# A change to a kernel

A Trainium2 kernel in Tile for eight cores. Each change is traced through the code before it is run; then its result is given, and at the end why.

## The inputs

From the reference program:

~~~python
kernel_name = 'mk_macaron_d1_jaxref_r8_a7a9cc'
~~~

The reference program's inputs, by name, type and shape, before any split over the cores:

~~~text
L0_attn_x: bfloat16 [8, 512, 128]
L0_attn_w_qkv: bfloat16 [192, 128]
L0_attn_w_proj: bfloat16 [128, 128]
L0_attn_q_gain: bfloat16 [16]
L0_ffn_router_w: bfloat16 [8, 128]
L0_ffn_rg: bfloat16 [8, 128, 512]
L0_ffn_ru: bfloat16 [8, 128, 512]
L0_ffn_rd: bfloat16 [8, 512, 128]
L0_ffn_sg: bfloat16 [128, 1024]
L0_ffn_su: bfloat16 [128, 1024]
L0_ffn_sd: bfloat16 [1024, 128]
~~~

## The kernel

This version passes the check below. Parts that the changes do not touch are left out, as marked.

~~~python
import contextlib
import itertools
import numpy as np
import ml_dtypes
import concourse.bass as bass
from concourse import mybir
AF = mybir.ActivationFunctionType
ALU = mybir.AluOpType
AX = mybir.AxisListType
BF = mybir.dt.bfloat16
F16 = mybir.dt.float16
F32 = mybir.dt.float32
I32 = mybir.dt.int32
EPS = float(np.finfo(np.float32).eps)
GRP = [list(range(8))]
W = 104
CAP = 640.0
OFF = 1000.0
ASC = 1.0 / 64
GMAX = 21.0
def input_shard_spec():
    return {"L0_attn_x": (("core_a", "core_b", "hbm"), None, None)}
def bc(ap, axis, n):
    u = ap.unsqueeze(axis)
    shape = list(u.shape)
    shape[axis] = n
    return u.to_broadcast(shape)
def kernel(tc, ins, outs):
    nc = tc.nc
    V, A, G, T, S = nc.vector, nc.scalar, nc.gpsimd, nc.tensor, nc.sync
# ... lines 31 to 34 left out
    c16 = np.concatenate([np.eye(128), ut, np.ones((128, 128)), np.tile(np.arange(W)[None] - OFF, (128, 1)), ut - 1.0,
                          np.tile(np.arange(128)[None], (128, 1)), tok, np.tile(128.0 * np.arange(6)[None], (128, 1)),
                          np.tile((np.arange(16) > 0)[None], (128, 1))], 1).astype(np.float16)
# ... lines 38 to 41 left out
    tie = np.tile((-1e-30 * np.arange(8))[None], (128, 1))
# ... lines 43 to 45 left out
    c32 = np.concatenate([np.eye(128), cs, tie, selh, np.tile(640.0 * np.arange(8)[None], (128, 1))], 1).astype(np.float32)
# ... lines 47 to 50 left out
    with tc.sbuf_pool(name="w", bufs=1) as wp, tc.sbuf_pool(name="a", bufs=1) as ap, tc.sbuf_pool(name="s", bufs=2) as sp:
      if True:
        x0 = wp.tile([128, 4, 128], BF, name="x0")
        vpid = V.partition_id()
        dum = wp.tile([128, 1], F32, name="dum")
# ... lines 56 to 59 left out
        k16 = wp.tile([128, NC16], F16, name="k16")
        A.dma_start(out=k16[:, 0:384], in_=c16_d[:, 0:384])
        A.dma_start(out=k16[:, 384:NC16], in_=c16_d[:, 384:NC16])
        rw = wp.tile([8, 128], BF, name="rw")
        S.dma_start(out=rw[:], in_=ins["L0_ffn_router_w"][:, :])
        k32 = wp.tile([128, 212], F32, name="k32")
        A.dma_start(out=k32[:], in_=c32_d[:, :])
        tw = wp.tile([64, 5, 128], BF, name="tw")
        S.dma_start(out=tw[:, 0:3, :], in_=ins["L0_attn_w_qkv"].rearrange("(k p) h -> p k h", p=64))
        S.dma_start(out=tw[:, 3:5, :], in_=ins["L0_attn_w_proj"].rearrange("(k p) h -> p k h", p=64))
        sg = wp.tile([128, 1024], BF, name="sg")
        su = wp.tile([128, 1024], BF, name="su")
        sd = wp.tile([128, 8, 128], BF, name="sd")
# ... lines 73 to 75 left out
        gain_b = wp.tile([128, 16], BF, name="gain_b")
        S.dma_start(out=gain_b[:], in_=ins["L0_attn_q_gain"][:].unsqueeze(0).to_broadcast([128, 16]))
        pid = S.partition_id()
        rmask = wp.tile([128, 16], F32, name="rmask")
        S.dma_start(out=rmask[:], in_=tri_d[bass.ds(pid, 1), :].to_broadcast([128, 16]))
        eg = wp.tile([128, 1, 512], BF, name="eg")
        eu = wp.tile([128, 1, 512], BF, name="eu")
        ed = wp.tile([128, 4, 128], BF, name="ed")
# ... lines 84 to 86 left out
        rg = wp.tile([128, 8, 512], BF, name="rg")
        ru = wp.tile([128, 8, 512], BF, name="ru")
        rd = wp.tile([128, 8, 4, 128], BF, name="rd")
        def load_experts():
            for e in range(8):
                S.dma_start(out=rg[:, e], in_=ins["L0_ffn_rg"][e])
                S.dma_start(out=ru[:, e], in_=ins["L0_ffn_ru"][e])
                S.dma_start(out=rd[:, e], in_=ins["L0_ffn_rd"][e].rearrange("(p c) h -> p c h", c=4))
# ... lines 95 to 99 left out
        thr, rst = k16[:, o + 320:o + 326], k16[:, o + 326:o + 342]
        id16, u16, one16, iot = k16[:, 0:128], k16[:, 128:256], k16[:, 256:384], k16[:, 384:384 + W]
        QX = [ap.tile([128, 4, 128], F16, name="Q%d" % i) for i in range(2)]
        KS = [ap.tile([128, 4, 128], F16, name="K%d" % i) for i in range(2)]
        for t in QX + KS:
            G.memset(t[:], 0.0)
        for s in range(2):
            G.memset(KS[s][:].rearrange("p i (g c) -> p i g c", g=4)[:, :, :, 9 * s + 8:9 * s + 9], 1.0)
        KT = [[ap.tile([128, 512], F16, name="KT%d%d" % (s, g)) for g in range(4)] for s in range(2)]
        for t in KT[0] + KT[1]:
            G.memset(t[:], 0.0)
        va = ap.tile([128, 4, 4, 9], F16, name="va")
        G.memset(va[:], 1.0)
        rwT = wp.tile([128, 8], F32, name="rwT")
        rwb = wp.tile([128, 8], BF, name="rwb")
        rsum = wp.tile([128, 8], F32, name="rsum")
        idb = wp.tile([128, 128], BF, name="idb")
        V.tensor_copy(idb[:], id16)
        oneb = wp.tile([128, 128], BF, name="oneb")
        V.tensor_copy(oneb[:], one16)
        with tc.psum_pool(name="pp0", bufs=1) as pp0:
            pr = pp0.tile([128, 8], BF, name="pr", tag="m")
# ... lines 122 to 124 left out
            ps = pp0.tile([128, 8], F32, name="ps", tag="m2")
            T.matmul(ps[:], lhsT=oneb[:], rhs=rwb[:], start=True, stop=True)
            V.tensor_copy(rsum[:], ps[:])
        def rsqrt(v, n, iters, nm):
            *_, y = rsqrt_steps(v, n, iters, nm)
            return y
        def rsqrt_steps(v, n, iters, nm):
            y = sp.tile([128, n], F32, name="ry" + nm, tag="ry%d" % n)
            t = sp.tile([128, n], F32, name="rt" + nm, tag="rt%d" % n)
            u = sp.tile([128, n], F32, name="ru" + nm, tag="ru%d" % n)
            V.tensor_scalar(t[:].bitcast(I32), v.bitcast(I32), 1, None, ALU.logical_shift_right)
            yield
            V.tensor_scalar(y[:].bitcast(I32), t[:].bitcast(I32), -1.0, float(0x5F3759DF), ALU.mult, ALU.add)
            V.tensor_scalar(u[:], v, -0.5, None, ALU.mult)
            yield
            for _ in range(iters):
# ... lines 141 to 147 left out
        epsb = wp.tile([128, 2], F32, name="epsb")
        G.memset(epsb[:, 0:1], EPS)
        G.memset(epsb[:, 1:2], 1e-5)
        def rsqrt_act(out, v, scale, col):
            A.activation(out, v, AF.Ln, scale=scale, bias=epsb[:, col:col + 1])
            A.activation(out, out, AF.Exp, scale=-0.5)
        mhalf = wp.tile([128, 4], F32, name="mhalf")
        G.memset(mhalf[:], -0.5)
        iot8 = wp.tile([128, W, 8], F16, name="iot8")
        G.tensor_copy(iot8[:], bc(iot, 2, 8))
        x1 = ap.tile([128, 4, 128], F32, name="x1")
        x2 = ap.tile([128, 4, 128], F32, name="x2")
        wTs = []
        QT = [ap.tile([128, 512], F16, name="QT%d" % X) for X in range(2)]
        gains = ap.tile([128, 16], F32, name="gains")
        gmi = ap.tile([128, 1], I32, name="gmi")
        def gain_steps():
            gm = ap.tile([128, 1], F32, name="gm")
            V.tensor_scalar(gains[:], gain_b[:], float(1.0 / np.sqrt(np.float32(8))), None, ALU.mult)
            V.tensor_reduce(gm[:], gain_b[:], axis=AX.X, op=ALU.max, apply_absolute_value=True)
            V.tensor_scalar(gm[:], gm[:], GMAX, None, ALU.is_gt)
            V.tensor_copy(gmi[:], gm[:])
        def query_transposes(a, pt):
            pq = pt([128, 2, 256], F16, "pqt")
            for X in range(2):
                for b in range(2):
                    T.transpose(pq[:, X, 128 * b:128 * b + 128], QX[X][:, 2 * a + b, :], id16)
            for X in range(2):
                (V.tensor_copy if a else A.copy)(QT[X][:, 256 * a:256 * a + 256], pq[:, X, :])
        def true_max(a, pt):
            for X in range(2):
                for g in range(4):
                    for s in range(2):
                        for i in (2 * a, 2 * a + 1):
                            n = 128 * i + 128
                            pf = pt([128, 512], F32, "pfb")
                            T.matmul(pf[:, 0:n], lhsT=QT[X][:, 128 * i:n], rhs=KT[s][g][:, 0:n], start=True, stop=True)
                            fb = sp.tile([128, 512], F32, name="fb", tag="fb")
                            V.tensor_copy(fb[:, 0:n], pf[:, 0:n])
                            G.affine_select(fb[:, n - 128:n], fb[:, n - 128:n], [[-1, 128]], ALU.is_ge, -1e30, base=0, channel_multiplier=1)
                            V.tensor_reduce(QX[X][:, i, 32 * g + 9 * s + 8:32 * g + 9 * s + 9], fb[:, 0:n], axis=AX.X, op=ALU.max, negate=True)
            query_transposes(a, pt)
        def prep(a, x, pt):
            r = slice(2 * a, 2 * a + 2)
            copy = A.copy
            def small(n, shape, dt=F32):
                return ap.tile(shape, dt, name="%s_%d" % (n, a))
            st, mv, rs = small("pst", [128, 2, 6]), small("pmv", [128, 2, 2]), small("prs", [128, 2])
            for b in range(2):
                V.bn_stats(st[:, b, :], x[:, 2 * a + b, :])
            for b in range(2):
                V.bn_aggr(mv[:, b, :], st[:, b, :])
            rsqrt_act(rs[:], mv[:, :, 1], 1.0, 1)
            yield
            h16 = small("ph16", [128, 2, 128], F16)
            if a:
                nb = small("pnb", [128, 2])
                G.tensor_tensor(nb[:], mv[:, :, 0], rs[:], ALU.mult)
                G.tensor_scalar(nb[:], nb[:], -1.0, None, ALU.mult)
                for b in range(2):
                    A.activation(h16[:, b, :], x[:, 2 * a + b, :], AF.Identity, bias=nb[:, b:b + 1], scale=rs[:, b:b + 1])
                yield
            ph = pt([128, 256], F16, "pha")
            for b in range(2):
                if a == 0:
                    V.tensor_scalar(h16[:, b, :], x[:, 2 * a + b, :], mv[:, b, 0:1], rs[:, b:b + 1], ALU.subtract, ALU.mult)
                T.transpose(ph[:, 128 * b:128 * b + 128], h16[:, b, :], id16)
            if a == 0:
                yield
            hT = small("phT", [128, 256], F16)
            copy(hT[:].rearrange("p (q b) -> p b q", b=2), ph[:].rearrange("p (b q) -> p b q", b=2))
            yield
            pq = pt([128, 2, 256], F32, "pqkv")
            for b in range(2):
                T.matmul(pq[:, b, 0:192], lhsT=hT[:, 128 * b:128 * b + 128], rhs=wTs[0][:, 0:192], start=True, stop=True)
            sq = small("psq", [128, 2, 160])
            A.activation(sq[:], pq[:, :, 0:160], AF.Square)
            kk = small("pkk", [128, 2, 4, 8])
            if a == 0:
                yield
            V.tensor_copy(kk[:], pq[:, :, 128:160].rearrange("p i (h d) -> p i h d", d=8))
            V.tensor_copy(va[:, r, :, 0:8], pq[:, :, 160:192].rearrange("p i (g d) -> p i g d", d=8))
            qv = pq[:, :, 0:128].rearrange("p i (h d) -> p i h d", d=8)
            if a:
                yield
            cs = cst[:, r]
            t1, t2 = small("pt1", [128, 2, 16, 8]), small("pt2", [128, 2, 16, 8])
            k1, k2 = small("pk1", [128, 2, 4, 8]), small("pk2", [128, 2, 4, 8])
            ss, rr_ = small("pss", [128, 40]), small("prr", [128, 40])
            V.tensor_tensor(t1[:], qv, bc(cs[:, :, 0:8], 2, 16), ALU.mult)
            V.tensor_reduce(ss[:], sq[:].rearrange("p i (h d) -> p (i h) d", d=8), axis=AX.X, op=ALU.add)
            rsqrt_act(rr_[:], ss[:], 1.0 / 8, 0)
            V.tensor_tensor(t2[:, :, :, 0:4], qv[:, :, :, 4:8], bc(cs[:, :, 8:12], 2, 16), ALU.mult)
            V.tensor_tensor(t2[:, :, :, 4:8], qv[:, :, :, 0:4], bc(cs[:, :, 12:16], 2, 16), ALU.mult)
            eng = G
            eng.tensor_tensor(k1[:], kk[:], bc(cs[:, :, 0:8], 2, 4), ALU.mult)
            eng.tensor_tensor(k2[:, :, :, 0:4], kk[:, :, :, 4:8], bc(cs[:, :, 8:12], 2, 4), ALU.mult)
            eng.tensor_tensor(k2[:, :, :, 4:8], kk[:, :, :, 0:4], bc(cs[:, :, 12:16], 2, 4), ALU.mult)
            eng.tensor_tensor(k1[:], k1[:], k2[:], ALU.add)
            yield
            rr = rr_[:].rearrange("p (i h) -> p i h", i=2)
            for s in range(2):
                dst = KS[s][:, r].rearrange("p i (g c) -> p i g c", g=4)[:, :, :, 9 * s:9 * s + 8]
                V.tensor_tensor(dst, k1[:], bc(rr[:, :, 16:20], 3, 8), ALU.mult)
            V.tensor_tensor(t1[:], t1[:], t2[:], ALU.add)
            V.tensor_tensor(rr[:, :, 0:16], rr[:, :, 0:16], bc(gains[:], 1, 2), ALU.mult)
            def assemble_q():
                for X in range(2):
                    for s in range(2):
                        dst = QX[X][:, r].rearrange("p i (g c) -> p i g c", g=4)[:, :, :, 9 * s:9 * s + 8]
                        rxs = rr[:, :, 0:16].rearrange("p i (g X s) -> p i g X s", X=2, s=2)[:, :, :, X, s]
                        src = t1[:].rearrange("p i (g X s) d -> p i g X s d", X=2, s=2)[:, :, :, X, s, :]
                        V.tensor_tensor(dst, src, bc(rxs, 3, 8), ALU.mult)
            if a:
                assemble_q()
                yield
            pk = pt([128, 2, 256], F16, "pkt")
            for s in range(2):
                for b in range(2):
                    T.transpose(pk[:, s, 128 * b:128 * b + 128], KS[s][:, 2 * a + b, :], id16)
            if a == 0:
                assemble_q()
            for g in range(4):
                for s in range(2):
                    (V.tensor_copy if a or g > 1 else A.copy)(KT[s][g][32 * g:32 * g + 32, 256 * a:256 * a + 256], pk[32 * g:32 * g + 32, s, :])
                if a and g == 1:
                    yield
                    query_transposes(a, pt)
            if a == 0:
                query_transposes(a, pt)
            yield
        i128r = wp.tile([128, 128, 8], F16, name="i128r")
        msk = wp.tile([128, 2, 128], BF, name="msk")
        w3 = tw[:].rearrange("p k (g c) -> p (k g) c", c=64)
        tab = ap.tile([64, 10, 64], F32, name="t_ab")
        tsc = ap.tile([64, 10], BF, name="t_sc")
        thp = ap.tile([64, 10], F32, name="t_thp")
        thn = ap.tile([64, 10], F32, name="t_thn")
        q1 = ap.tile([64, 10, 64], BF, name="t_q1")
        q2 = ap.tile([64, 10, 64], BF, name="t_q2")
        def tern_a():
            A.activation(tab[:], w3, AF.Abs)
        tsm = ap.tile([64, 10], F32, name="t_sm")
        def tern_b():
            V.tensor_reduce(tsm[:], tab[:], axis=AX.X, op=ALU.add)
        def tern_b2():
            V.tensor_scalar(tsc[:], tsm[:], 1.0 / 64, None, ALU.mult)
            V.tensor_scalar(tsc[:], tsc[:], float(np.float32(ml_dtypes.bfloat16(1e-8))), None, ALU.max)
            V.tensor_scalar(thp[:], tsc[:], 0.501953125, None, ALU.mult)
            V.tensor_scalar(thn[:], tsc[:], -0.501953125, None, ALU.mult)
        def tern_c(k):
            if k == 0:
                V.tensor_tensor(q1[:], w3, bc(thp[:], 2, 64), ALU.is_gt)
            else:
                V.tensor_tensor(q2[:], w3, bc(thn[:], 2, 64), ALU.is_lt)
        def tern_d():
            G.tensor_tensor(q1[:], q1[:], q2[:], ALU.subtract)
            G.tensor_tensor(q1[:], q1[:], bc(tsc[:], 2, 64), ALU.mult)
            G.tensor_tensor(q1[:], q1[:], w3, ALU.subtract)
            G.tensor_tensor(q1[:], q1[:], w3, ALU.add)
        def tern_e(pm):
            pt = pm.tile([128, 320], BF, name="t_pt", tag="m")
            q1v = q1[:].rearrange("p (k g) c -> p k (g c)", g=2)
            for k in range(5):
                T.transpose(pt[:, 64 * k:64 * k + 64], q1v[:, k, :], idb[0:64, 0:64])
            wT = wp.tile([128, 320], BF, name="wT")
            A.copy(wT[:], pt[:])
            return wT
        hd = nc.dram_tensor("hd", [8, 128, 1024], F16)
        ed_d = nc.dram_tensor("ed_d", [8, 5, 128, 128], F32)
        def gather(out, table, idx):
            G.indirect_dma_start(out=out, out_offset=None, in_=table, in_offset=bass.IndirectOffsetOnAxis(ap=idx, axis=0))
        preps = []
        alloc = {}
        def pt_(shape, dt, n):
            return alloc["pt"](shape, dt, n)
        def ffn_ep(x, y):
            with tc.psum_pool(name="epm", bufs=3) as pm, tc.psum_pool(name="epacc", bufs=1) as pacc, \
                    tc.psum_pool(name="epg", bufs=2) as pg, tc.psum_pool(name="epu", bufs=2) as pu:
                ET = mybir.EngineType
                alloc["pt"] = lambda shape, dt, n: pm.tile(shape, dt, name=n, tag="m")
                with tc.manual_schedule(engines={ET.PE, ET.Activation, ET.DVE, ET.Pool, ET.SP}):
                    ffn_ep_body(x, y, pg, pu, pacc, pm)
                big = nc.values_load(gmi[0:1, 0:1], min_val=0, max_val=1)
                with tc.If(big > 0):
                    true_max(0, pt_)
        def ffn_ep_body(x, y, pg, pu, pacc, pm):
            nm = "E"
            def small(n, shape, dt=F32):
                return sp.tile(shape, dt, name=n + nm, tag=n + nm, bufs=1)
            xT = sp.tile([128, 512], BF, name="xT" + nm, tag="xT", bufs=1)
            pt = pm.tile([128, 512], BF, name="pt" + nm, tag="m")
            for j in range(4):
                T.transpose(pt[:, 128 * j:128 * j + 128], x[:, j, :], idb[:])
            A.copy(xT[:], pt[:])
            tern_a()
            pl = pm.tile([128, 4, 8], F32, name="pl" + nm, tag="m")
            for j in range(4):
                T.matmul(pl[:, j, :], lhsT=xT[:, 128 * j:128 * j + 128], rhs=rwb[:], start=True, stop=True)
            st = small("st", [128, 4, 6])
            mv = small("mv", [128, 4, 2])
            for j in range(4):
                V.bn_stats(st[:, j, :], x[:, j, :])
            for j in range(4):
                V.bn_aggr(mv[:, j, :], st[:, j, :])
            vv = small("vv", [128, 8])
            V.tensor_scalar(vv[:, 0:4], mv[:, :, 1], 1e-5, None, ALU.add)
            V.tensor_scalar(vv[:, 4:8], mv[:, :, 1], 1.0 + EPS, EPS * 1e-5, ALU.mult, ALU.add)
            ms = small("ms", [128, 4, 8])
            V.tensor_tensor(ms[:], bc(mv[:, :, 0], 2, 8), bc(rsum[:], 1, 4), ALU.mult)
            steps = rsqrt_steps(vv[:], 8, 3, nm)
            next(steps)
            V.tensor_tensor(ms[:], bc(tieb, 1, 4), ms[:], ALU.subtract)
            next(steps)
            L = small("L", [128, 4, 8])
# ... lines 363 to 377 left out
            V.tensor_tensor(mk[:], L[:], bc(m2[:], 2, 8), ALU.is_ge)
            *_, rs = steps
            mall = small("mall", [128, 8, 32], F16)
            hx = small("hx", [128, 4, 2, 128], F16)
            with tc.collective(replica_groups=GRP, shared_outs=[mall[:], hd[:, :, :]], sems=2) as cc:
# ... lines 383 to 385 left out
                for j in range(4):
                    V.tensor_scalar(h32[:, j, :], x[:, j, :], mv[:, j, 0:1], rs[:, j:j + 1], ALU.subtract, ALU.mult)
                A.copy(hx[:, :, 0, :], h32[:])
                tern_b()
                V.tensor_tensor(hx[:, :, 1, :], h32[:], hx[:, :, 0, :], ALU.subtract)
                cc.wait_inc(rm, inc, acquire=[mall[:]])
                inc2 = cc.remote_dma_broadcast_einops(hd[:, :, :], hx[:].rearrange("p j k c -> p (j k c)"), remote_sem=rh, repeat="R p f -> S R p f")
# ... lines 393 to 395 left out
            for k in range(2):
                ph = pm.tile([128, 512], F16, name="ph%d" % k + nm, tag="m")
                for j in range(4):
                    T.transpose(ph[:, 128 * j:128 * j + 128], hx[:, j, k, :], id16)
                hTk = sp.tile([128, 512], F16, name="hT%d" % k + nm, tag="hT%d" % k, bufs=1)
                A.copy(hTk[:], ph[:])
                hT.append(hTk)
            def gate_up(i, gT, N, wg, wu, cw):
                pgt = pg.tile([128, 512], F32, name="g" + i + nm, tag="g")
                put = pu.tile([128, 512], F32, name="u" + i + nm, tag="u")
                for dst, w in ((pgt, wg), (put, wu)):
                    for c in range(cw):
                        for k in range(2):
                            T.matmul(dst[:, N * c:N * c + N], lhsT=w(c), rhs=gT[k], start=(k == 0), stop=(k == 1))
                return pgt, put
            def product(i, gu, act, eng):
                sl = sp.tile([128, 512], F32, name="sl" + i + nm, tag="sl")
                A.activation(sl[:], gu[0][:], AF.Silu)
                a32 = sp.tile([128, 512], F32, name="a32" + i + nm, tag="a32", bufs=6)
                V.tensor_tensor(a32[:], gu[1][:], sl[:], ALU.mult)
                def split():
                    A.copy(act[0], a32[:])
                    eng.tensor_tensor(act[1], a32[:], act[0], ALU.subtract)
                return split
            sgv, suv = (w[:].rearrange("p (m c) -> p c m", c=8) for w in (sg, su))
            acts = [sp.tile([128, 8, 512], BF, name="acts%d" % k + nm, tag="acts%d" % k, bufs=1) for k in range(2)]
            def shared_gu(c):
                return gate_up("s%d" % c, [h[:] for h in hT], 512, lambda _: sgv[:, c, :], lambda _: suv[:, c, :], 1)
            def shared_prod(c, gu, eng):
                return product("s%d" % c, gu, [acts[k][:, c, :] for k in range(2)], eng)
# ... lines 426 to 433 left out
            pr = pm.tile([128, 16, 2], F32, name="pr" + nm, tag="m")
            T.matmul(pr[:], lhsT=um1, rhs=bc(M2[:], 2, 2), start=True, stop=False, skip_group_check=True)
            T.matmul(pr[:, :, 1], lhsT=id16, rhs=me[:, :, 0], start=False, stop=False, skip_group_check=True)
            T.matmul(pr[:], lhsT=one16, rhs=bc(Ci[:], 2, 2), start=False, stop=True, skip_group_check=True)
            gu = shared_gu(0)
# ... lines 439 to 450 left out
            Bs = [sp.tile([128, 128, 8], F16, name="B%d" % q + nm, tag="B%d" % q, bufs=1) for q in range(4)]
            def onehot(q):
                V.tensor_tensor(Bs[q][:], i128r[:], bc(lo[:, 8 * q:8 * q + 8], 1, 128), ALU.is_equal)
            onehot(0)
            gd = small("gd", [128, 32, 5], F16)
            V.tensor_tensor(gd[:], ge[:, :, 0:5], ge[:, :, 1:6], ALU.subtract)
            AV = small("AV", [128, 32, 2, 5], F16)
            V.tensor_tensor(AV[:], bc(gd[:], 2, 2), bc(mt[:], 3, 5), ALU.mult)
            pi = pm.tile([128, 2, 5], F32, name="pi" + nm, tag="m")
# ... lines 460 to 464 left out
            acc = pacc.tile([128, 4, 128], F32, name="acc" + nm, tag="acc")
            def warm(n):
                for _ in range(n):
                    T.matmul(acc[:].rearrange("p j h -> p (j h)"), lhsT=id16, rhs=hT[0][:], start=True, stop=True, skip_group_check=True)
            gu2 = shared_gu(2)
            idx = small("idx", [128, 5], I32)
# ... lines 471 to 473 left out
            gx = [sp.tile([128, 256], F16, name="gx%d" % t, tag="gx%d" % t, bufs=1) for t in range(5)]
# ... lines 475 to 490 left out
            def stage_t(t):
                ph = pm.tile([128, 2, 128], F16, name="phg%d" % t + nm, tag="m")
                for k in range(2):
                    T.transpose(ph[:, k, :], gx[t][:, 128 * k:128 * k + 128], id16)
                gTs[t] = sp.tile([128, 2, 128], F16, name="gT%d" % t, tag="gT", bufs=3)
                V.tensor_copy(gTs[t][:], ph[:])
            def stage_g(t):
                gus[t] = gate_up("e%d" % t, [gTs[t][:, k, :] for k in range(2)], 128, lambda c: egv[:, c, :], lambda c: euv[:, c, :], 4)
            def stage_p(t):
                acs[t] = [sp.tile([128, 4, 128], BF, name="ace%d%d" % (k, t), tag="ac%d" % k, bufs=3) for k in range(2)]
                splits[t] = product("e%d" % t, gus[t], [a[:].rearrange("p c t -> p (c t)") for a in acs[t]], V)
            def stage_e(t):
                pe = pm.tile([128, 128], F32, name="pe%d" % t + nm, tag="m")
                for k in range(2):
                    for c in range(4):
                        T.matmul(pe[:], lhsT=acs[t][k][:, c, :], rhs=ed[:, c, :], start=(c == 0 and k == 0), stop=(c == 3 and k == 1))
                A.copy(eo[:, t, :], pe[:])
            def shared_down(c):
                for j in range(4):
                    for k in range(2):
                        T.matmul(acc[:, j, :], lhsT=acts[k][:, c, 128 * j:128 * j + 128], rhs=sd[:, c, :], start=(c == 0 and j == 0 and k == 0), stop=(c == 7 and k == 1), skip_group_check=True)
            with tc.collective(replica_groups=GRP, shared_outs=[ed_d[:, :, :, :]], sems=5) as cc:
                incs = []
                def send(t0, t1):
                    incs.append(cc.remote_dma_broadcast_einops(ed_d[:, t0:t1], eo[:, t0:t1, :], remote_sem=cc.sems[len(incs)], repeat="R p t f -> S R t p f", exact_deps=True))
# ... lines 516 to 523 left out
                pf = pm.tile([128, 4, 8], F32, name="pf" + nm, tag="m")
                full = pf[:].rearrange("p (a b) e -> p a b e", a=2)
                mk4 = mk[:].rearrange("p (a b) e -> p a b e", b=2)
                for b in range(2):
                    T.matmul(full, lhsT=u16, rhs=bc(mk4[:, :, b, :], 2, 2), start=(b == 0), stop=False, skip_group_check=True)
                T.matmul(full[:, :, 1, :], lhsT=id16, rhs=mk4[:, :, 0, :], start=False, stop=False, skip_group_check=True)
                for b in range(2):
                    T.matmul(full[:, 1, :, :], lhsT=one16, rhs=bc(mk4[:, 0, b, :], 1, 2), start=False, stop=False, skip_group_check=True)
# ... lines 532 to 568 left out
                eq2 = small("eq2", [128, 4, 8])
                V.tensor_tensor(eq2[:], mk[:], eq[:], ALU.subtract)
                V.tensor_tensor(vs[:, :, 0, :], val[:], eq[:], ALU.mult)
                V.tensor_tensor(vs[:, :, 1, :], val[:], eq2[:], ALU.mult)
# ... lines 573 to 594 left out
            rb = [sp.tile([128, 128], F32, name="rb%d" % i, tag="rb%d" % i, bufs=1) for i in range(8)]
# ... lines 596 to 610 left out
            def combine(a):
                for k, dst in ((0, ys), (1, y)):
                    for j in (2 * a, 2 * a + 1):
                        V.scalar_tensor_tensor(dst[:, j, :], rb[2 * j + k][:], w12[:, j, k:k + 1], ys[:, j, :], ALU.mult, ALU.add)
            def shared_half(a):
                V.scalar_tensor_tensor(ys[:, 2 * a:2 * a + 2, :], acc[:, 2 * a:2 * a + 2, :], 0.5, x[:, 2 * a:2 * a + 2, :], ALU.mult, ALU.add)
# ... lines 617 to 633 left out
        def attn_ffn(x):
            ET = mybir.EngineType
# ... lines 636 to 638 left out
            def small(n, shape, dt=F32):
                return ap.tile(shape, dt, name=n + nm)
# ... lines 641 to 649 left out
            STt = sp.tile([128, 2, 2, 8, 128], F16, name="STg", tag="acts1", bufs=1)
            ST = [STt[0:W, a] for a in range(2)]
            oh = [[small("oh%d%d" % (a, b), [128, W, 8], F16) for b in range(2)] for a in range(2)]
            ohw = [[sp.tile([128, 8, W], F16, name="ohw%d%d" % (a, b), tag="a32", bufs=6) for b in range(2)] for a in range(2)]
            ev = [small("ev%d" % a, [W, 8, 128], F16) for a in range(2)]
            x3 = [small("x3%d" % a, [128, 256], BF) for a in range(2)]
            evt = sp.tile([128, 2, 8, 256], BF, name="every", tag="acts0", bufs=1)
# ... lines 657 to 661 left out
            with tc.psum_pool(name="tacc", bufs=1) as pacc, tc.psum_pool(name="tm", bufs=1) as pm:
                yp = [pacc.tile([128, 2, 16, 9], F32, name="yp%d" % a, tag="acc%d" % a) for a in range(2)]
                counts, rks = {}, {}
                def gather_in(a, f, ohs, tag):
                    pd = (pm if tag in ("m", "n") else pacc).tile([128, 4, W], F32, name="pd", tag=tag)
                    for b in range(2):
                        T.matmul(pd[:], lhsT=hs[a][:, b, :], rhs=ohs[b][:, :, 4 * f:4 * f + 4].rearrange("p c e -> p e c"), start=(b == 0), stop=(b == 1))
                    return pd
                def transp(a, b, ohs, tag):
                    pw = (pm if tag in ("m", "n") else pacc).tile([128, 8, 128], F16, name="pw", tag=tag)
                    for e in range(8):
                        T.transpose(pw[0:W, e, :], ohs[b][:, e, :], id16)
                    return pw
                def chain(a, tags):
# ... lines 676 to 678 left out
                    def pt(shape, dt, n):
                        k[0] += 1
                        tag = tags[k[0] % len(tags)]
                        return (pm if tag in ("m", "n") else pacc).tile(shape, dt, name="%s%d" % (n, a), tag=tag)
                    rc = ap.tile([128, 2, 16], F32, name="rc%d" % a)
                    V.reciprocal(rc[:], yp[a][:, :, :, 8])
                    yn = ap.tile([128, 2, 128], F16, name="yn%d" % a)
# ... lines 686 to 691 left out
                    yT = ap.tile([128, 256], F16, name="yT%d" % a)
                    copy(yT[:], py[:])
                    ysq = ap.tile([128, 256], F16, name="ysq%d" % a)
                    if a:
                        A.activation(ysq[:], py[:], AF.Square)
                    else:
                        V.tensor_tensor(ysq[:], yT[:], yT[:], ALU.mult)
                    yield
                    pp = pt([128, 258], F32, "pp")
                    yv = yT[:].rearrange("p (q b) -> p b q", b=2)
                    sv = ysq[:].rearrange("p (q b) -> p b q", b=2)
# ... lines 703 to 706 left out
                    v2 = ap.tile([128, 2], F32, name="v2%d" % a)
                    V.tensor_scalar(v2[:], pp[:, 256:258], 1.0 / 128, EPS, ALU.mult, ALU.add)
                    ry = ap.tile([128, 2], F32, name="ry%d" % a)
                    G.tensor_tensor(ry[:], v2[:], mhalf[:, 0:2], ALU.pow)
                    yield
                    st = ap.tile([128, 2, 6], F32, name="st%d" % a)
                    xc = ap.tile([128, 2, 128], F32, name="xc%d" % a)
                    vv = ap.tile([128, 2], F32, name="vv%d" % a)
                    rs = ap.tile([128, 2], F32, name="rs%d" % a)
                    nmean = ap.tile([128, 2], F32, name="nmean%d" % a)
                    for b in range(2):
                        j = 2 * a + b
                        V.scalar_tensor_tensor(x2[:, j, :], pp[:, 128 * b:128 * b + 128], ry[:, b:b + 1], x[:, j, :], ALU.mult, ALU.add)
                        if a:
                            V.bn_stats(st[:, b, :], x2[:, j, :])
                            V.bn_aggr(mv[:, j, :], st[:, b, :])
                            V.tensor_scalar(nmean[:, b:b + 1], mv[:, j, 0:1], -1.0, None, ALU.mult)
                    if a == 0:
                        for b in range(2):
                            V.bn_stats(st[:, b, :], x2[:, 2 * a + b, :])
                        yield
                        for b in range(2):
                            V.bn_aggr(mv[:, 2 * a + b, :], st[:, b, :])
                    V.tensor_scalar(vv[:], mv[:, r, 1], 1e-5, None, ALU.add)
                    if a:
                        yield
                    G.tensor_tensor(rs[:], vv[:], mhalf[:, 0:2], ALU.pow)
                    for b in range(2):
                        if a:
                            A.activation(xc[:, b, :], x2[:, 2 * a + b, :], AF.Identity, bias=nmean[:, b:b + 1])
                        else:
                            V.tensor_scalar(xc[:, b, :], x2[:, 2 * a + b, :], mv[:, 2 * a + b, 0:1], None, ALU.subtract)
                        if a and b == 0:
                            yield
                    yield
                    px = pt([128, 256], F32, "px")
                    for b in range(2):
                        T.transpose(px[:, 128 * b:128 * b + 128], xc[:, b, :], id32)
                    xcT = ap.tile([128, 256], F32, name="xcT%d" % a)
                    copy(xcT[:], px[:])
                    for b in range(2):
                        if a:
                            A.activation(hs[a][:, b, :], xc[:, b, :], AF.Identity, scale=rs[:, b:b + 1])
                        else:
                            V.tensor_scalar(hs[a][:, b, :], xc[:, b, :], rs[:, b:b + 1], None, ALU.mult)
                    yield
                    pl = pt([128, 2, 8], F32, "pl")
                    for b in range(2):
                        T.matmul(pl[:, b, :], lhsT=xcT[:, 128 * b:128 * b + 128], rhs=rwT[:], start=True, stop=True)
# ... lines 756 to 759 left out
                    V.tensor_tensor(eq[:, r], L[:, r], bc(m1[:, r], 2, 8), ALU.is_equal)
                    ph = pt([128, 256], F16, "ph")
                    for b in range(2):
                        T.transpose(ph[:, 128 * b:128 * b + 128], hs[a][:, b, :], id16)
                    copy(hT[a], ph[:])
                    yield
                    if a == 0:
                        yield
                    pk = pt([128, 24], F32, "pk")
                    lrk = pk[:, 0:16].rearrange("p (b e) -> p b e", b=2)
                    for b in range(2):
                        T.matmul(lrk, lhsT=u16, rhs=bc(mk[:, 2 * a + b, :], 1, 2), start=(b == 0), stop=False, skip_group_check=True)
                    T.matmul(lrk[:, 1, :], lhsT=id16, rhs=mk[:, 2 * a, :], start=False, stop=True, skip_group_check=True)
                    for b in range(2):
                        T.matmul(pk[:, 16:24], lhsT=one16, rhs=mk[:, 2 * a + b, :], start=(b == 0), stop=(b == 1), skip_group_check=True)
                    rk = rks[a] = ap.tile([128, 2, 8], F16, name="rk%d" % a)
                    V.scalar_tensor_tensor(rk[:], mk[:, r], -OFF, lrk, ALU.mult, ALU.add)
                    V.tensor_copy(lr[:, a, :], pk[:])
                    if a:
                        V.tensor_tensor(cnt[:], lr[:, 0, 16:24], lr[:, 1, 16:24], ALU.add)
# ... lines 780 to 791 left out
                    for f in range(2):
                        pd = gather_in(a, f, oh[a], tags[f % len(tags)])
                        (V.tensor_copy if f else copy)(hg[a][:, 4 * f:4 * f + 4, :], pd[:])
                        yield
                def units_of(a):
                    for gp in range(2):
                        kt = 2 * a + 1
                        yield a, gp, [(X, s, kt, 128 * kt, 128, True) for X in range(2) for s in range(2)]
                        for kt in range(2 * a, -1, -1):
                            for X in range(2):
                                yield a, gp, [(X, s, kt, 256 * a, 256, kt == 2 * a) for s in range(2)]
                started = [False, False]
                def scores(psc, a, gp, pieces):
                    sc = psc.tile([128, 2, 512], F32, name="sc", tag="gu")
                    for gi in range(2):
                        g, o = 2 * gp + gi, 0
                        for X, s, kt, q0, N, diag in pieces:
                            T.matmul(sc[:, gi, o:o + N], lhsT=KT[s][g][:, 128 * kt:128 * kt + 128], rhs=QT[X][:, q0:q0 + N], start=True, stop=True)
                            o += N
                    return sc
                def expo(sc, a, gp, pieces):
                    P = sp.tile([128, 2, 512], BF, name="P", tag="P", bufs=5)
                    A.activation(P[:], sc[:], AF.Exp)
                    return P
                def masks(P, a, gp, pieces):
                    o = 0
                    for i, (X, s, kt, q0, N, diag) in enumerate(pieces):
                        blk = P[:, :, o:o + 128]
                        if diag and i % 2:
                            G.affine_select(blk, blk, [[0, 2], [1, 128]], ALU.is_ge, 0.0, base=0, channel_multiplier=-1)
                        elif diag:
                            V.tensor_tensor(blk, blk, msk[:], ALU.mult)
                        o += N
                def values(P, a, gp, pieces):
                    for gi in range(2):
                        g, o = 2 * gp + gi, 0
                        for X, s, kt, q0, N, diag in pieces:
                            for c in range(N // 128):
                                b = (q0 // 128 + c) % 2
                                T.matmul(yp[a][:, b, 4 * g + 2 * X + s, :], lhsT=P[:, gi, o:o + 128], rhs=va[:, kt, g, :], start=not started[a], stop=(kt == 0), skip_group_check=True)
                                started[a] = True
                                o += 128
                sgv, suv = (w[:].rearrange("p (m c) -> p c m", c=8) for w in (sg, su))
                def hidden(pg, pu, rhs, N, wg, wu, between, pool, after, tag="actg"):
                    pgt = pg.tile([128, 512], F32, name="g" + nm, tag="g")
                    put = pu.tile([128, 512], F32, name="u" + nm, tag="u")
# ... lines 838 to 841 left out
                    sl = sp.tile([128, 512], F16, name="sl" + nm, tag="slg", bufs=3)
# ... lines 843 to 845 left out
                    act = sp.tile([128, 512], F16, name="act" + nm, tag=tag, bufs=6 if tag == "actg" else 2)
                    if pool:
                        ups = sp.tile([128, 512], F16, name="ups" + nm, tag="upsg", bufs=3)
                        A.activation(ups[:, 0:n], put[:, 0:n], AF.Copy, scale=ASC)
                        G.tensor_tensor(act[:, 0:n], ups[:, 0:n], sl[:, 0:n], ALU.mult)
                    else:
                        V.scalar_tensor_tensor(act[:, 0:n], put[:, 0:n], ASC, sl[:, 0:n], ALU.mult, ALU.mult)
                    if after:
                        between()
                    return act
                def expert_hidden(pg, pu, e, rhs, between, pool, after, tag="actg"):
                    rgv, ruv = (w[:, e].rearrange("p (m c) -> p c m", c=4) for w in (rg, ru))
                    return hidden(pg, pu, rhs, W, [rgv[:, c, :] for c in range(4)], [ruv[:, c, :] for c in range(4)], between, pool, after, tag)
                def expert_down(pe, e, act):
                    for c in range(4):
                        T.matmul(pe[0:W, e % 4, :], lhsT=act[:, W * c:W * c + W], rhs=rd[:, e, c, :], start=(c == 0), stop=(c == 3), skip_group_check=True)
                acc = [None, None]
                def first(a):
                    if acc[a] is None:
                        acc[a] = pacc.tile([128, 2, 128], F32, name="acc%d" % a + nm, tag="acc%d" % a)
                        return True
                    return False
                pes = {}
                def up(pg, pu, a, u, between, pool, after):
                    if u < 4:
                        return hidden(pg, pu, hT[a], 256, [sgv[:, 2 * u + i, :] for i in range(2)], [suv[:, 2 * u + i, :] for i in range(2)], between, pool, after)
                    return expert_hidden(pg, pu, u - 4, hg[a][:, u - 4, :], between, pool, after)
                def down(a, u, act):
# ... lines 874 to 880 left out
                    if e % 4 == 0:
                        pes[a] = pm.tile([128, 4, 128], F32, name="pe%d" % a, tag="n")
                    expert_down(pes[a], e, act)
                    if e % 4 == 3:
                        A.copy(ev[a][:, e - 3:e + 1, :], pes[a][0:W])
                def scatter(a, es=range(8), bs=range(2)):
                    for e in es:
                        for b in bs:
                            st_ = first(a)
                            T.matmul(acc[a][:, b, :], lhsT=ST[a][:, b, e, :], rhs=ev[a][:, e, :], start=st_, stop=(e == 7), skip_group_check=True)
                def finish_half(a):
                    V.scalar_tensor_tensor(x3[a][:].rearrange("p (b h) -> p b h", b=2), acc[a][:], 0.5 / ASC, x2[:, 2 * a:2 * a + 2, :], ALU.mult, ALU.add)
                    send(a)
                def weights():
                    vv2 = small("vv2", [128, 4])
                    V.tensor_scalar(vv2[:], mv[:, :, 1], 1.0 + EPS, EPS * 1e-5, ALU.mult, ALU.add)
                    rs2 = small("rs2", [128, 4])
                    G.tensor_tensor(rs2[:], vv2[:], mhalf[:], ALU.pow)
                    dd = small("dd", [128, 4])
                    V.tensor_tensor(dd[:], m2, m1, ALU.subtract)
                    yield
                    V.tensor_tensor(dd[:], dd[:], rs2[:], ALU.mult)
                    counts["cc"].wait_inc(counts["cc"].sems[0], 16, acquire=[call[:]])
                    counts["cm"].__exit__(None, None, None)
                    cm = small("cm", [128, 8, 8])
                    V.tensor_tensor(cm[:], call[:].rearrange("p r e -> p e r"), bc(rmask[:, 0:8], 1, 8), ALU.mult)
# ... lines 907 to 914 left out
                    V.scalar_tensor_tensor(wa[:], fv, CAP, eq[:], ALU.is_lt, ALU.mult)
                    V.tensor_scalar(wb[:], wb[:], 0.5, None, ALU.mult)
                    V.tensor_tensor(wa[:], wb[:], wa[:], ALU.subtract)
                    yield
                    th = small("th", [128, 4])
                    A.activation(th[:], dd[:], AF.Tanh, scale=0.5)
                    V.tensor_tensor(wa[:], wa[:], bc(th[:], 2, 8), ALU.mult)
                    V.tensor_tensor(wv[:], wa[:], wb[:], ALU.add)
                    yield
                    yield
                    for a in range(2):
                        for b in range(2):
                            (G if a else V).tensor_tensor(ohw[a][b][:], oh[a][b][:].rearrange("p c e -> p e c"), bc(wv[:, 2 * a + b, :], 2, W), ALU.mult)
                    yield
                    yield
# ... lines 930 to 939 left out
                def send(a):
                    with tc.collective(replica_groups=GRP, shared_outs=[every[a]], sems=1) as cc:
                        (recv,) = cc.sems
                        cc.remote_dma_broadcast_einops(every[a], x3[a][:], remote_sem=recv, repeat="R p f -> S p R f")
                        cc.wait_inc(recv, 16, acquire=[every[a]])
                    S.dma_start(out=out_d.rearrange("r (a p b) h -> a p r (b h)", a=2, b=2)[a], in_=every[a])
                def step(g):
                    return next(g, "end") is None
                def overflow(pg, pu):
                    acc2 = pacc.tile([128, 512], F32, name="acc2", tag="acc1")
                    wo = sp.tile([128, 4, 8], F16, name="wo", tag="wo")
# ... lines 951 to 953 left out
                    pw = pm.tile([8, 4, 128], F16, name="pwo", tag="m")
                    for j in range(4):
                        T.transpose(pw[:, j, :], wo[:, j, :], id16)
                    wt = sp.tile([8, 512], F16, name="wto", tag="wto")
                    V.tensor_copy(wt[:], pw[:].rearrange("p j c -> p (j c)"))
                    for e in range(8):
                        pb = pm.tile([128, 512], F32, name="pbo", tag="m")
                        T.matmul(pb[:], lhsT=id16[0:8, e:e + 1].to_broadcast([8, 128]), rhs=wt[:], start=True, stop=True)
                        rgv, ruv = (w[:, e].rearrange("p (m c) -> p c m", c=4) for w in (rg, ru))
                        for c in range(4):
                            act = hidden(pg, pu, hTa[:], 512, [rgv[:, c, :]], [ruv[:, c, :]], lambda: None, False, False, "act2")
                            V.tensor_tensor(act[:], act[:], pb[:], ALU.mult)
                            T.matmul(acc2[:], lhsT=rd[:, e, c, :], rhs=act[:], start=(e + c == 0), stop=(e + c == 10), skip_group_check=True)
                    o32 = sp.tile([128, 512], F32, name="o32", tag="fb")
                    V.tensor_scalar(o32[:], acc2[:], 0.5 / ASC, None, ALU.mult)
                    po = pm.tile([128, 512], F32, name="po", tag="m")
                    for j in range(4):
# ... lines 971 to 974 left out
                alloc["pt"] = lambda shape, dt, n: pm.tile(shape, dt, name=n, tag=next(turn))
                with contextlib.ExitStack() as region:
                    region.enter_context(tc.manual_schedule(engines=man))
                    with tc.psum_pool(name="psc", bufs=2) as psc:
                        units = list(units_of(0)) + list(units_of(1))
                        sc = scores(psc, *units[0])
                        late = []
                        for n, u in enumerate(units):
                            P = expo(sc, *u)
                            if n + 1 < len(units):
                                sc = scores(psc, *units[n + 1])
                            if n >= 8:
                                step(c0)
                            masks(P, *u)
                            if n < 5:
                                step(preps[0])
                            if n == 0:
                                step(preps[0])
                            if n == 4:
                                region.close()
                                big = nc.values_load(gmi[0:1, 0:1], min_val=0, max_val=1)
                                with tc.If(big > 0):
                                    true_max(1, pt_)
                                region.enter_context(tc.manual_schedule(engines=man))
                            late.append((P,) + u)
                            if len(late) > 2:
                                values(*late.pop(0))
                    A.preload_act_table_set("silu_and_others")
                    with tc.psum_pool(name="tpg", bufs=2) as pg, tc.psum_pool(name="tpu", bufs=2) as pu:
                        queue = []
                        wg = weights()
                        def between(n):
                            if n == 5:
                                step(c0)
                            if n != 3:
                                step(c1)
                            if n >= 9 and n != 10:
                                step(wg)
                        order = [(0, u) for u in range(12)] + [(1, u) for u in range(4, 12)] + [(1, u) for u in range(4)]
                        for v in late:
                            values(*v)
                        step(c1)
                        for n, (a, u) in enumerate(order):
                            act = up(pg, pu, a, u, lambda: between(n), n in (2, 3, 7, 8, 9, 11, 12, 13, 20), n >= 12)
# ... lines 1019 to 1034 left out
~~~

## The check

Each version is built for the chip and then run in the instruction-level simulator with its race detector on. The run must end, and the outputs must be finite and agree with the reference within bounds. A version can fail by a data race, a semaphore race, a deadlock, NaN or inf, wrong values, a read of memory that it has not written, or a refusal by the build. The simulator fills memory that was never written with NaN and refuses most reads of bytes that still belong to an earlier tile. Tile gives a tile its slot at its first write; tiles of one tag take their slots in the order in which the code first writes them, while other ready work may be reordered; a deadlock over slots is found when the kernel is built. The race detector takes semaphore waits and drains, with what follows from them, as order. Queue order serves between TensorE's matmuls and transposes, except in the row-tile case below; on another engine it does not order a compute instruction's write after an earlier compute instruction's read, whatever the distance. It also counts as data races, when nothing orders them, two engines on one PSUM bank and 32-partition quadrant, reads included; two matmuls from different row tiles of one tiling mode into one bank and quadrant; and two Pool instructions in which different Q7 cores both read or both write the same 16 partitions, the cores being counted from each operand's start partition. A wait on an engine's compute instruction covers its earlier compute instructions. Most reads of SBUF or PSUM bytes last written under another tensor's name are refused, padding included.

## Change 1, to the kernel above

~~~diff
--- before.py
+++ after.py
@@ -168,12 +168,11 @@
             V.tensor_scalar(gm[:], gm[:], GMAX, None, ALU.is_gt)
             V.tensor_copy(gmi[:], gm[:])
         def query_transposes(a, pt):
-            pq = pt([128, 2, 256], F16, "pqt")
             for X in range(2):
+                pq = pt([128, 256], F16, "pqt%d" % X)
                 for b in range(2):
-                    T.transpose(pq[:, X, 128 * b:128 * b + 128], QX[X][:, 2 * a + b, :], id16)
-            for X in range(2):
-                (V.tensor_copy if a else A.copy)(QT[X][:, 256 * a:256 * a + 256], pq[:, X, :])
+                    T.transpose(pq[:, 128 * b:128 * b + 128], QX[X][:, 2 * a + b, :], id16)
+                (V.tensor_copy if a or X else A.copy)(QT[X][:, 256 * a:256 * a + 256], pq[:])
         def true_max(a, pt):
             for X in range(2):
                 for g in range(4):
@@ -200,17 +199,12 @@
             rsqrt_act(rs[:], mv[:, :, 1], 1.0, 1)
             yield
             h16 = small("ph16", [128, 2, 128], F16)
+            for b in range(2):
+                (G if a else V).tensor_scalar(h16[:, b, :], x[:, 2 * a + b, :], mv[:, b, 0:1], rs[:, b:b + 1], ALU.subtract, ALU.mult)
             if a:
-                nb = small("pnb", [128, 2])
-                G.tensor_tensor(nb[:], mv[:, :, 0], rs[:], ALU.mult)
-                G.tensor_scalar(nb[:], nb[:], -1.0, None, ALU.mult)
-                for b in range(2):
-                    A.activation(h16[:, b, :], x[:, 2 * a + b, :], AF.Identity, bias=nb[:, b:b + 1], scale=rs[:, b:b + 1])
                 yield
             ph = pt([128, 256], F16, "pha")
             for b in range(2):
-                if a == 0:
-                    V.tensor_scalar(h16[:, b, :], x[:, 2 * a + b, :], mv[:, b, 0:1], rs[:, b:b + 1], ALU.subtract, ALU.mult)
                 T.transpose(ph[:, 128 * b:128 * b + 128], h16[:, b, :], id16)
             if a == 0:
                 yield
@@ -236,7 +230,8 @@
             ss, rr_ = small("pss", [128, 40]), small("prr", [128, 40])
             V.tensor_tensor(t1[:], qv, bc(cs[:, :, 0:8], 2, 16), ALU.mult)
             V.tensor_reduce(ss[:], sq[:].rearrange("p i (h d) -> p (i h) d", d=8), axis=AX.X, op=ALU.add)
-            rsqrt_act(rr_[:], ss[:], 1.0 / 8, 0)
+            if a == 0:
+                rsqrt_act(rr_[:], ss[:], 1.0 / 8, 0)
             V.tensor_tensor(t2[:, :, :, 0:4], qv[:, :, :, 4:8], bc(cs[:, :, 8:12], 2, 16), ALU.mult)
             V.tensor_tensor(t2[:, :, :, 4:8], qv[:, :, :, 0:4], bc(cs[:, :, 12:16], 2, 16), ALU.mult)
             eng = G
@@ -245,6 +240,8 @@
             eng.tensor_tensor(k2[:, :, :, 4:8], kk[:, :, :, 0:4], bc(cs[:, :, 12:16], 2, 4), ALU.mult)
             eng.tensor_tensor(k1[:], k1[:], k2[:], ALU.add)
             yield
+            if a:
+                rsqrt_act(rr_[:], ss[:], 1.0 / 8, 0)
             rr = rr_[:].rearrange("p (i h) -> p i h", i=2)
             for s in range(2):
                 dst = KS[s][:, r].rearrange("p i (g c) -> p i g c", g=4)[:, :, :, 9 * s:9 * s + 8]
@@ -261,15 +258,15 @@
             if a:
                 assemble_q()
                 yield
-            pk = pt([128, 2, 256], F16, "pkt")
+            pk = [pt([128, 256], F16, "pkt%d" % s) for s in range(2)]
             for s in range(2):
                 for b in range(2):
-                    T.transpose(pk[:, s, 128 * b:128 * b + 128], KS[s][:, 2 * a + b, :], id16)
+                    T.transpose(pk[s][:, 128 * b:128 * b + 128], KS[s][:, 2 * a + b, :], id16)
             if a == 0:
                 assemble_q()
             for g in range(4):
                 for s in range(2):
-                    (V.tensor_copy if a or g > 1 else A.copy)(KT[s][g][32 * g:32 * g + 32, 256 * a:256 * a + 256], pk[32 * g:32 * g + 32, s, :])
+                    (V.tensor_copy if a or s else A.copy)(KT[s][g][32 * g:32 * g + 32, 256 * a:256 * a + 256], pk[s][32 * g:32 * g + 32, :])
                 if a and g == 1:
                     yield
                     query_transposes(a, pt)
@@ -988,8 +985,6 @@
                             masks(P, *u)
                             if n < 5:
                                 step(preps[0])
-                            if n == 0:
-                                step(preps[0])
                             if n == 4:
                                 region.close()
                                 big = nc.values_load(gmi[0:1, 0:1], min_val=0, max_val=1)
~~~

### Trace

1. Diff, hunk by hunk.
   - `query_transposes`: one PSUM tile `pqt` [128,2,256] F16 becomes two, `pqt0` and `pqt1` [128,256] F16. X=1 with a=0 is evacuated by VectorE.
   - `prep`, h16: for a=1 the `pnb` tile, two Pool ops and two ACT Identity ops go; Pool `tensor_scalar` writes `h16`. For a=0 the VectorE op moves above the `pt(...)` of `pha`.
   - `prep`, rsqrt: for a=1 `rsqrt_act(rr_...)` moves behind the yield.
   - `prep`, pk: `pkt` becomes `pkt0` and `pkt1`, one per s; a=0 copies s=0 on ACT and s=1 on VectorE.
   - Attention loop: the second `step(preps[0])` at n=0 goes.

2. h16. For a=1 Pool reads `x` (SBUF `x1`), `mv` and `rs`, and writes `h16`, SBUF F16 [128,128] per b. No PSUM operand appears, so the rule that GpSimd cannot touch PSUM is kept. The scalars `mv[:, b, 0:1]` and `rs[:, b:b + 1]` are both F32 [128,1]. `mv` comes from `bn_aggr`, `rs` from `rsqrt_act(rs[:], mv[:, :, 1], 1.0, 1)` before the first yield. (x-mean)*rs is the same function as x*rs + (-mean*rs). All Pool operands start at partition 0, so each core keeps its own 16 partitions. No remaining printed line reads `nb`.

3. rsqrt move. Does any line read `rr_` before the new place? The first reader is `rr = rr_[:].rearrange(...)` and then `V.tensor_tensor(dst, k1[:], bc(rr[:, :, 16:20], 3, 8), ALU.mult)`, both after the moved call. `ss` is written by `V.tensor_reduce(ss[:], sq...)` in the segment before. Tile adds the cross-engine waits. This closes.

4. a=0 in `ffn_ep`. `alloc["pt"]` is `pm.tile(..., tag="m")` with `bufs=3`. With a=0 the order is `pkt0`, `pkt1`, `assemble_q`, all eight KT copies, then `query_transposes(a, pt)`. `pqt0` and `pqt1` therefore come after the last reader of `pkt0`/`pkt1` in code order. Whichever slots they take, the releases depend only on earlier instructions: ACT copies for s=0, VectorE copies for s=1. No cycle. The two evacuating engines now read different tiles, and each PSUM tile is padded to a bank of its own, so ACT and VectorE do not share a bank here. KT copies read `32 * g` and write `32 * g`; shapes [32,256] agree.

5. Segments of `prep(1)`, counted by yields:
   - 1: stats and `rs`; 2: `h16`; 3: `pha`, `hT`; 4: `pqkv`, `sq`, `kk`, `va`;
   - 5: `t1`, `t2`, `k1`; 6: `KS`, `assemble_q`; 7: `pkt` transposes and KT copies for g=0,1, then the yield in `if a and g == 1`;
   - 8: `query_transposes(1)`, KT copies for g=2,3, final yield.
   
   The count is eight before and after the change. The loop gave 5+1=6 steps and now gives 5 (n=0..4).

6. Does the lost step leave segment 8 undone? `units_of(0)` yields 2*(1+2)=6 units, `units_of(1)` 2*(1+6)=14. At n=5 `scores(psc, *units[6])` reads `QT[X][:, 384:512]`, written only by `query_transposes(1)`. The old total needed at least two steps outside the loop; the new one needs three. Steps on the same generator outside the printed lines are left out, so whether two or three exist cannot be read. With only two, `QT` columns 256:512 are unwritten at run time (the copy in `true_max(1, pt_)` lies under `tc.If(big > 0)`), which is a read of unwritten memory. With three or more, segment 8 is reached by n=4. This stays possible.

7. Segments 7 and 8 with a=1 under the attention allocator. The printed line is `pm.tile(shape, dt, name=n, tag=next(turn))`, with `pm` opened as `tc.psum_pool(name="tm", bufs=1)`. How many slots can `turn` reach? PSUM has 8 banks. `psc` tiles [128,2,512] F32 are 4096 B, two banks, `bufs=2`: 4 banks. `yp` 0 and 1 hold `acc0` and `acc1`: 2*16*9*4 = 1152 B, one bank each: 2 banks. That leaves 2 banks for `pm`, whose tags elsewhere are "m" and "n". So at most two slots serve `pt_`.

8. Before the change: `pkt` takes one slot, `pqt` the other. `pkt` is still to be read by the g=2,3 copies when `pqt` is first written, but the second slot is free of it. Two tiles, two slots, consistent with the passing code.

9. After the change, segment 7: `pkt0` takes one slot and `pkt1` the other when the transposes write them. VectorE copies g=0 and g=1 for both s. Yield. Segment 8 starts with `query_transposes(a, pt)`: `pqt0` is first written by the PE transpose of `QX[0]`. Its slot belongs to `pkt0` or `pkt1`; either is still to be read by `V.tensor_copy` of `pk[s][32 * g:32 * g + 32, :]` for g=2 and 3. A release depends on all accessors, so this transpose needs those copies.

10. Where do those copies stand? In code they come after `(V.tensor_copy if a or X else A.copy)(QT[X]..., pq[:])`, which for a=1 is VectorE and reads `pqt0`. If VectorE keeps code order: PE transpose of `pqt0` waits for VectorE's g=2 and g=3 copies; these stand behind VectorE's QT copy; that one waits for the PE transpose. That is a closed cycle. Could the scheduler lift the g=2,3 copies? Outside a manual region it could, as they are ready. Here the loop runs inside `tc.manual_schedule(engines=man)`, and `region.close()` comes after the n=4 step. `man` itself is left out; the counterpart in `ffn_ep` names PE, Activation, DVE, Pool and SP. If `man` holds DVE, the cycle stands.

11. Could segments 7 and 8 run in `ffn_ep`, with three slots? Then at least seven or eight steps would precede the loop and the loop's steps would be largely idle; the printed steps at n=0..4 with `true_max(1, pt_)` right after n=4 point to segment 8 falling in this loop. If `pkt0` and `pkt1` landed on one tag with `bufs=1`, the stop would come even earlier: `pkt1` could not be written before all `pkt0` copies, while the copies interleave s.

12. Ranking. The slot cycle of steps 9 and 10 is found when the kernel is built, ahead of any run, provided segment 8 is traced and DVE is in `man`. The unwritten `QT` of step 6 is the alternative if one step is short, and arises only at run time. The h16, rsqrt and a=0 changes close. The forecast is a deadlock over the two PSUM slots, with four tiles `pkt0`, `pkt1`, `pqt0`, `pqt1` wanted where two fitted.

Verdict before the run: it deadlocks (chance of passing: 17 in 100).

### Result

The version deadlocked.

~~~text
concourse.bass_interp.DeadlockException: Deadlock detected!
Tile pqt0_1450 (needed by I-1451, InstMatmult from kernel.py::174) is waiting for a slot of tag 'n' of pool 'tm' (bufs=1); all of that tag's slots are held by pkt0_1423.
If the tiles on a line above must be live at the same time, raise bufs= for their tag or give some of them another tag.
Core 0, ins I-1452, InstMatmult from kernel.py::174 deadlocked waiting for instruction I-1451, InstMatmult from kernel.py::174 to start in instruction I-1452
Core 0, ins I-1453, InstTensorCopy from kernel.py::175 deadlocked waiting for instruction I-1452, InstMatmult from kernel.py::174 to complete in instruction I-1453
Core 0, ins I-1453, InstTensorCopy from kernel.py::175 deadlocked waiting for instruction I-1451, InstMatmult from kernel.py::174 to complete in instruction I-1453
Core 0, ins I-1455, InstMatmult from kernel.py::174 deadlocked waiting for instruction I-1452, InstMatmult from kernel.py::174 to start in instruction I-1455
Core 0, ins I-1457, InstTensorCopy from kernel.py::175 deadlocked waiting for instruction I-1453, InstTensorCopy from kernel.py::175 to start in instruction I-1457
Core 0, ins I-1458, InstTensorCopy from kernel.py::269 deadlocked waiting for instruction I-1457, InstTensorCopy from kernel.py::175 to start in instruction I-1458
Core 0, ins I-1459, InstTensorCopy from kernel.py::269 deadlocked waiting for instruction I-
~~~

## Trying a fix

Steps 9 and 10 found it: `pqt0_1450` needs tag 'n' of `tm`, held by `pkt0_1423`; the copies at line 269 (I-1458, I-1459) queue behind line 175's I-1453 and I-1457. The message is cut at I-1459. The repair must issue the remaining `pk` copies first.

~~~diff
--- before.py
+++ after.py
@@ -270,7 +270,5 @@
                 if a and g == 1:
                     yield
-                    query_transposes(a, pt)
-            if a == 0:
-                query_transposes(a, pt)
+            query_transposes(a, pt)
             yield
         i128r = wp.tile([128, 128, 8], F16, name="i128r")
~~~

All readers of `pkt0` and `pkt1` now precede both `pqt` tiles, so two slots suffice. Tiles, yields and the shorter loop stay. Step 6's missing-step risk looks small: the numbers 1423 and 1450 leave no room for the 32 matmuls of `true_max(1, pt_)` between them, so segment 8 is traced before it. A hidden race or value fault elsewhere in the change remains the main doubt. Chance of passing: 86 in 100.

The patched version passed the check.

The run confirms that with all `pk` copies ahead of `query_transposes(a, pt)` the two slots serve; it was not run on a chip. The patch cures the fault. For a=1 the `QT` transposes and copies now wait for the `KT` copies of g=2 and 3. "The repair must issue the remaining `pk` copies first" is too strong: one `pkt` and one `pqt`, as before the change, also fit. No hunk was tested alone.

## Why change 1 failed

The deciding rule is that a tile gets no slot until the accessors of the tile that holds it are done, and the message shows it. Before the change `pkt` and `pqt` were one tile each, so `pqt` could take a slot that `pkt` did not hold, and the copies for g=2 and 3 could stand behind the `QT` copies without harm.

On a chip. The build stops while the instructions are being ordered, so no program exists and nothing reaches a chip.

The trace in hindsight. Steps 9 and 10 decided it. The result settles that segment 8 runs with the pool `tm`, and that VectorE's order is held there, both left open because `man` and the other steps of `preps[0]` are left out.

Step 6 is right in "The old total needed at least two steps outside the loop; the new one needs three": eight segments less six or five loop steps leave two or three. Whether the left-out lines supply the third step could not be read there. The patched version leaves the loop's step count alone and passes, so that doubt is closed.

Step 7 bounded the slots by a count of banks, since `turn` is left out; the message shows tag 'n' with bufs=1.

To carry over. When one PSUM tile is split into two inside a manually ordered region, count the slots of its tags, and check whether the last reads of a tile that holds its slot stand, in an engine's held order, behind an instruction that waits for the later tile's first write.
